# A change to a kernel

A Trainium2 kernel in raw Bass. Each change is traced through the code before it is run; then its result is given, and at the end why.

## The inputs

The reference program's inputs, by name, type and shape:

~~~text
x: float32 [3125, 128]
src: int32 [103125]
dst: int32 [103125]
edge_type_8: int32 [103125]
edge_weight: float32 [103125]
L0_gnn_V: float32 [4, 128, 128]
L0_gnn_w_comp: float32 [8, 4]
L0_gnn_loop_w: float32 [128, 128]
L0_gnn_bias: float32 [128]
L0_gnn_ffn_w: float32 [128, 128]
L0_gnn_ffn_b: float32 [128]
L0_gnn_ln_g: float32 [128]
L0_gnn_ln_b: float32 [128]
L1_gnn_Wq1: float32 [128, 128]
L1_gnn_bq1: float32 [128]
L1_gnn_Wk1: float32 [128, 128]
L1_gnn_bk1: float32 [128]
L1_gnn_Wv1: float32 [128, 128]
L1_gnn_bv1: float32 [128]
L1_gnn_Ws1: float32 [128, 128]
L1_gnn_bs1: float32 [128]
L1_gnn_Wq2: float32 [128, 128]
L1_gnn_bq2: float32 [128]
L1_gnn_Wk2: float32 [128, 128]
L1_gnn_bk2: float32 [128]
L1_gnn_Wv2: float32 [128, 128]
L1_gnn_bv2: float32 [128]
L1_gnn_Ws2: float32 [128, 128]
L1_gnn_bs2: float32 [128]
~~~

## The kernel

This version passes the check below. Parts that the changes do not touch are left out, as marked.

~~~python
from contextlib import ExitStack
import concourse.bass as bass
from concourse import mybir
F32 = mybir.dt.float32
BF16 = mybir.dt.bfloat16
I32 = mybir.dt.int32
U32 = mybir.dt.uint32
ALU = mybir.AluOpType
ACT = mybir.ActivationFunctionType
AX = mybir.AxisListType
NODES, EDGES, D = 3125, 103125, 128
RELS, BASES = 8, 4
HEADS, HD = 2, 64
T = 25
R = NODES // T
# ... lines 16 to 21 left out
CW = 500
CH = 7
# ... lines 24 to 29 left out
class Steps:
    def __init__(self, eng, sem, done=0):
        self.eng, self.sem, self.done = eng, sem, done
    def __call__(self, ins):
        ins.then_inc(self.sem, 1)
        self.done = self.done + 1
        self.eng.wait_ge(self.sem, self.done)
def is_int(t):
    return isinstance(t, int)
def inside(t):
    return not is_int(t) or 0 <= t < T
def half(t, par):
    if is_int(t):
        return t // 2
    return (t - par) // 2
# ... lines 45 to 51 stand in the diff
        def dram(name, shape, dt):
            return nc.dram_tensor(name, shape, dt, kind="Internal").ap()
        m = {
            "rel_table": dram("rel_table", (RELS * NODES, D), F32),
# ... lines 56 to 98 stand in the diff
        def sb(name, shape, dt):
            return ctx.enter_context(nc.sbuf_tensor(name, shape, dt))
        def sem(name):
            return ctx.enter_context(nc.semaphore(name))
        x, xT, eye, ones, ps = m["x"], m["xT"], m["eye"], m["ones"], m["ps"]
        V = sb("V", [128, BASES, D], F32)
        comp = sb("comp", [128, RELS * BASES], F32)
        W = sb("W", [128, RELS, D], F32)
        rows = sb("rel_rows", [R, 2, RELS, D], F32)
        si = sb("src_int", [R, EC], I32)
        di = sb("dst_int", [R, EC], I32)
        dn = sb("dst_next", [R, SLOTS], I32)
        ti = sb("type_int", [R, EC], I32)
# ... lines 112 to 125 left out
        x_in, w_in, e_in, n_in = sem("x_in"), sem("w_in"), sem("e_in"), sem("n_in")
        const, dve, sent = sem("const"), sem("dve_p"), sem("sent")
        xt_ps, xt_ok, w_ok = sem("xt_ps"), sem("xt_ok"), sem("w_ok")
        rel_ps, rel_a, rel_v = sem("rel_ps"), sem("rel_a"), sem("rel_v")
        rel_out = [sem("rel_out0"), sem("rel_out1")]
        rec_ok, src_ok, pad_ok, cnt_ok, cnt_ps = sem("rec_ok"), sem("src_ok"), sem("pad_ok"), sem("cnt_ok"), sem("cnt_ps")
        block = ctx.enter_context(nc.Block())
        groups = [(g, min(4, T - g)) for g in range(0, T, 4)]
        @block.sync
        def _(sp):
            sp.dma_start(x[:, :, :], a["x"].rearrange("(t p) f -> p t f", p=R)).then_inc(x_in, 16)
            sp.dma_start(di[:, :], a["dst"].rearrange("(p n) -> p n", n=EC)).then_inc(e_in, 16)
            sp.dma_start(dn[0:R - 1, :], a["dst"].rearrange("(p n) -> p n", n=EC)[1:R, 0:SLOTS]).then_inc(e_in, 16)
            sp.dma_start(V[:, :, :], a["L0_gnn_V"].rearrange("b i o -> i b o")).then_inc(w_in, 16)
            sp.dma_start(comp[:, :], a["L0_gnn_w_comp"].rearrange("r b -> (r b)").partition_broadcast(128)).then_inc(w_in, 16)
# ... lines 141 to 151 left out
            for t in range(T):
                sp.wait_ge(rel_a, t + 1)
                sp.wait_ge(rel_v, t + 1)
                sp.dma_start(table[:, t], rows[:, t % 2]).then_inc(rel_out[t % 2], 16)
# ... lines 156 to 159 left out
        def _(pool):
            nc.gpsimd.iota(m["iota"][:, :], pattern=[[1, 128]], base=0, channel_multiplier=0,
                           allow_small_or_imprecise_dtypes=True).then_inc(const, 1)
            nc.gpsimd.memset(ones[:, :], 1.0).then_inc(const, 1)
            pool.wait_ge(const, 2)
            nc.gpsimd.affine_select(out=eye[:, :], in_=ones[:, :], compare_op=ALU.is_equal, fill=0.0, base=0,
                                    pattern=[[-1, 128]], channel_multiplier=1).then_inc(const, 1)
        @block.tensor
        def _(pe):
            pe.wait_ge(x_in, 16)
            pe.wait_ge(const, 3)
            for n, (g, k) in enumerate(groups):
                if n >= 2:
                    pe.wait_ge(xt_ok, n - 1)
                for i in range(k):
                    last = nc.tensor.transpose(ps[n % 2][0:128, i * R:(i + 1) * R], x[:, g + i, :], eye[0:R, 0:R])
                last.then_inc(xt_ps, 1)
            pe.wait_ge(cnt_ok, 1)
            nc.tensor.matmul(ps[2][:, 0:T + 4], ones[0:R, 0:128], count[:, :], start=True, stop=True).then_inc(cnt_ps, 1)
            pe.wait_ge(w_ok, 1)
            pe.wait_ge(xt_ok, len(groups))
            for t in range(T):
                if t >= 2:
                    pe.wait_ge(rel_a, t - 1)
                    pe.wait_ge(rel_v, t - 1)
                for h in range(2):
                    last = nc.tensor.matmul(ps[4 + 2 * (t % 2) + h][0:R, :], xT[:, t * R:(t + 1) * R],
                                            W[:, 4 * h:4 * h + 4, :], start=True, stop=True)
                last.then_inc(rel_ps, 1)
        @block.scalar
        def _(act):
            for n, (g, k) in enumerate(groups):
                act.wait_ge(xt_ps, n + 1)
                nc.scalar.copy(xT[:, g * R:(g + k) * R], ps[n % 2][:, 0:k * R]).then_inc(xt_ok, 1)
            for t in range(T):
                act.wait_ge(rel_ps, t + 1)
                if t >= 2:
                    act.wait_ge(rel_out[t % 2], 16 * (t // 2))
                nc.scalar.copy(rows[:, t % 2, 0:4, :], ps[4 + 2 * (t % 2)][0:R, :].rearrange("p (r f) -> p r f", f=D)).then_inc(rel_a, 1)
        @block.vector
        def _(v):
# ... lines 201 to 246 left out
            then(V_.tensor_scalar(m["flag"][:, :], bad[:, 0:1], 0.0, None, ALU.is_gt))
# ... lines 248 to 252 left out
def message(nc, a, m):
    ctx = ExitStack()
    with ctx:
        def sb(name, shape, dt):
            return ctx.enter_context(nc.sbuf_tensor(name, shape, dt))
        def sem(name):
            return ctx.enter_context(nc.semaphore(name))
        h, xT, eye, ones, iota, starts, ps = (m[k] for k in ("h", "xT", "eye", "ones", "iota", "starts", "ps"))
# ... lines 261 to 283 left out
        bias = [sb(f"bias{i}", [128, NODES], F32) for i in range(2)]
# ... lines 285 to 287 left out
        psA, psS, psC, psT, psK = ps[0:2], ps[2], ps[3:5], ps[5:7], ps[7]
        const, w_in, dve, gps = sem("m_const"), sem("m_w_in"), sem("dve_m"), sem("pool_m")
# ... lines 290 to 296 left out
        c_ps, c_ok, t_ps, ln_ok, masked, bias_ok = (sem("c_ps"), sem("c_ok"), sem("t_ps"), sem("ln_ok"), sem("masked"),
# ... lines 298 to 300 left out
        cw = widths()
        block = ctx.enter_context(nc.Block())
        @block.gpsimd
        def _(pool):
# ... lines 305 to 357 left out
        def _(sp):
            sp.dma_start(loopw[:, 0:D], a["L0_gnn_loop_w"]).then_inc(w_in, 16)
            sp.dma_start(lbias[:, 0:D], a["L0_gnn_bias"].rearrange("(a n) -> a n", a=1)).then_inc(w_in, 16)
            sp.wait_ge(const, 2)
            def step(t, par):
                v = t - 2
                if inside(v):
                    sp.wait_ge(bias_ok, (v + 1) * CH)
                    sp.dma_start(m["bias"][bass.ds(v, 1), :, :].rearrange("a p n -> (a p) n"), bias[par][:, :]).then_inc(out_ok[par], 16)
            pipeline_loop(sp, step)
            sp.wait_ge(out_ok[0], 16 * ((T + 1) // 2))
            sp.wait_ge(out_ok[1], 16 * (T // 2))
        @block.vector
        def _(v_):
# ... lines 372 to 461 left out
        def _(pe):
# ... lines 463 to 510 left out
        def _(act):
            def step(t, par):
# ... lines 513 to 521 left out
                if inside(v):
# ... lines 523 to 532 left out
                    for j in range(CH):
# ... lines 534 to 537 left out
                        nc.scalar.activation(lns[(par + j) % 2][:, 0:cw[j]], psT[(par + j) % 2][0:R, 0:cw[j]], ACT.Ln,
                                             bias=tiny[0:R, :]).then_inc(ln_ok, 1)
            act.wait_ge(const, 2)
            pipeline_loop(act, step)
def message_any(nc, a, m):
    ctx = ExitStack()
    with ctx:
        def sb(name, shape, dt):
            return ctx.enter_context(nc.sbuf_tensor(f"{name}_any", shape, dt))
        def sem(name):
            return ctx.enter_context(nc.semaphore(f"{name}_any"))
        h, xT, ones, iota, ps = (m[k] for k in ("h", "xT", "ones", "iota", "ps"))
# ... lines 550 to 552 left out
        cur = sb("edge_now", [128, 4], F32)
        at = sb("rel_at", [128, 1], U32)
# ... lines 555 to 565 left out
        rows = sb("bias_rows", [128, NODES], F32)
# ... lines 567 to 570 left out
        cw = widths()
        SUMS = BLOCKS + 2
        CHAIN = 4 * BLOCKS + 3
        block = ctx.enter_context(nc.Block())
        @block.sync
        def _(sp):
            n = 128 * BLOCKS
            sp.dma_start(edges[:, :, :], m["records"][0:n, :].rearrange("(p n) c -> p n c", p=128)).then_inc(z["w_in"], 16)
            sp.dma_start(lohi[:, :, :], m["sources"][0:n, :].rearrange("(p n) c -> p n c", p=128)).then_inc(z["w_in"], 16)
            sp.dma_start(loopw[:, :], a["L0_gnn_loop_w"]).then_inc(z["w_in"], 16)
            sp.dma_start(lbias[:, :], a["L0_gnn_bias"].rearrange("(a n) -> a n", a=1)).then_inc(z["w_in"], 16)
            with sp.Fori(0, BLOCKS) as b:
                sp.wait_ge(z["g_in"], (b + 1) * 16)
                sp.dma_start(m["messages"][bass.ds(b, 1), :, :].rearrange("a p f -> (a p) f"), G[:, :]).then_inc(z["stored"], 16)
            sp.wait_ge(z["stored"], 16 * (BLOCKS + 1))
            with sp.Fori(0, T) as t:
                with sp.Fori(0, BLOCKS) as b:
                    sp.wait_ge(z["summed"], t * SUMS + b + 1)
                    sp.dma_start(G[:, :], m["messages"][bass.ds(b, 1), :, :].rearrange("a p f -> (a p) f")).then_inc(z["m_in"], 16)
                sp.wait_ge(z["dve"], 1 + (t + 1) * CHAIN)
                sp.dma_start(m["bias"][bass.ds(t, 1), :, :].rearrange("a p n -> (a p) n"), rows[:, :]).then_inc(z["bias_out"], 16)
            sp.wait_ge(z["bias_out"], 16 * (T + 1))
        @block.gpsimd
        def _(pool):
            nc.gpsimd.iota(every[:, :], pattern=[[1, NODES]], base=0, channel_multiplier=0,
                           allow_small_or_imprecise_dtypes=True).then_inc(z["iota_ok"], 1)
            nc.gpsimd.memset(spare[:, :], 0.0).then_inc(z["settled"], 1)
            with pool.Fori(0, BLOCKS) as b:
                pool.wait_ge(z["at_ok"], b + 1)
                pool.wait_ge(z["settled"], b + 1)
                nc.gpsimd.tensor_tensor(spare[:, :], spare[:, :], spare[:, :], ALU.add).then_inc(z["settled"], 1)
                nc.gpsimd.indirect_dma_start(out=G[:, :], out_offset=None, in_=m["rel_table"],
                                             in_offset=bass.IndirectOffsetOnAxis(ap=at[:, :], axis=0)).then_inc(z["g_in"], 16)
        @block.scalar
        def _(act):
            with act.Fori(0, T) as t:
                act.wait_ge(z["dve"], 1 + t * CHAIN)
                nc.scalar.copy(xt[:, :], xT[:, bass.ds(t * R, R)]).then_inc(z["xt_ok"], 1)
                act.wait_ge(z["summed"], (t + 1) * SUMS)
                for j in range(CH):
                    last = nc.scalar.activation(lns[:, CW * j:CW * j + cw[j]], ps[j][0:R, 0:cw[j]], ACT.Ln, bias=tiny[0:R, :])
                last.then_inc(z["ln_ok"], 1)
        @block.tensor
        def _(pe):
            pe.wait_ge(z["w_in"], 64)
# ... lines 616 to 634 left out
        def _(v):
# ... lines 636 to 640 left out
            v.wait_ge(z["w_in"], 64)
            v.wait_ge(z["iota_ok"], 1)
            V.scalar_tensor_tensor(srcs[:, :, 0], lohi[:, :, 1], float(R), lohi[:, :, 0], ALU.mult, ALU.add).then_inc(z["dve"], 1)
# ... lines 644 to 646 left out
            with v.Fori(0, BLOCKS) as b:
                v.wait_ge(z["stored"], (b + 1) * 16)
                V.tensor_copy(at[:, :], edges[:, bass.ds(b, 1), 0:1].rearrange("p a c -> p (a c)")).then_inc(z["at_ok"], 1)
# ... lines 650 to 678 left out
def first_norms(nc, a, m):
    ctx = ExitStack()
    with ctx:
        def sb(name, shape, dt):
            return ctx.enter_context(nc.sbuf_tensor(name, shape, dt))
        def sem(name):
            return ctx.enter_context(nc.semaphore(name))
        x, xT, h, eye, ones, ps = m["x"], m["xT"], m["h"], m["eye"], m["ones"], m["ps"]
        ffn = sb("ffn", [D, D], F32)
        ffnT = sb("ffnT", [D, D], F32)
        ffnb = sb("ffn_b", [1, D], F32)
        gain = sb("ln_g", [R, D], F32)
        shift = sb("ln_b", [R, D], F32)
        hT = [sb(f"hT{i}", [D, 4 * R], F32) for i in range(2)]
        y = [sb(f"y{i}", [R, 4, D], F32) for i in range(2)]
        stats = sb("stats", [R, 4, 6], F32)
        mean = sb("mean", [R, 4, 2], F32)
        rstd = sb("rstd", [R, 4, 1], F32)
        half_power = sb("minus_half", [R, 4, 1], F32)
# ... lines 698 to 703 stand in the diff
        def _(sp):
            sp.dma_start(ffn[:, :], a["L0_gnn_ffn_w"]).then_inc(w_in, 16)
# ... lines 706 to 711 stand in the diff
            for n in range(2 * len(groups)):
                k = groups[n // 2][1]
                pool.wait_ge(asked, n + 1)
                pool.wait_ge(rooted, 1)
                nc.gpsimd.tensor_tensor(rstd[:, 0:k, :], rstd[:, 0:k, :], half_power[:, 0:k, :], ALU.pow).then_inc(rooted, 1)
        @block.tensor
        def _(pe):
            def turn_h(n):
                g, k = groups[n]
                if n >= 2:
                    pe.wait_ge(h_ok, n - 1)
                for i in range(k):
                    last = nc.tensor.transpose(ps[n % 2][:, i * R:(i + 1) * R], h[:, g + i, :], eye[0:R, 0:R])
                last.then_inc(h_ps, 1)
            def turn_x(n):
                g, k = groups[n]
                pe.wait_ge(x_ok, n + 1)
# ... lines 729 to 732 left out
                last.then_inc(t_ps, 1)
            turn_h(0)
            pe.wait_ge(w_in, 64)
            nc.tensor.transpose(ps[6][:, 0:D], ffn[:, :], eye[:, :]).then_inc(f_ps, 1)
# ... lines 737 to 752 left out
        def _(act):
            def turn(n):
                g, k = groups[n]
                act.wait_ge(t_ps, n + 1)
                nc.scalar.copy(xT[:, g * R:(g + k) * R], ps[4 + n % 2][:, 0:k * R]).then_inc(t_ok, 1)
            act.wait_ge(f_ps, 1)
            nc.scalar.copy(ffnT[:, :], ps[6][:, 0:D]).then_inc(f_ok, 1)
            for n, (g, k) in enumerate(groups):
                act.wait_ge(h_ps, n + 1)
                if n >= 2:
                    act.wait_ge(y_ps, n - 1)
                nc.scalar.copy(hT[n % 2][:, 0:k * R], ps[n % 2][:, 0:k * R]).then_inc(h_ok, 1)
                if n >= 2:
                    turn(n - 2)
            for n in range(len(groups) - 2, len(groups)):
                turn(n)
        @block.vector
        def _(v):
            then = Steps(v, dve)
            V = nc.vector
            v.wait_ge(w_in, 64)
            for n, (g, k) in enumerate(groups):
                b = y[n % 2][:, 0:k, :]
                xs = x[:, g:g + k, :]
                v.wait_ge(y_ps, n + 1)
                V.tensor_tensor(b, ps[2 + n % 2][0:R, 0:k * D].rearrange("p (t f) -> p t f", f=D), xs, ALU.add).then_inc(y_ok, 1)
                v.wait_ge(y_ok, n + 1)
                then(norm_rows(V, then, b, b, stats, mean, rstd, k, 1.0e-8, asked, lambda: v.wait_ge(rooted, 2 * n + 2)))
                then(V.tensor_tensor(b, b, gain[:, :].unsqueeze(1).to_broadcast([R, k, D]), ALU.mult))
                then(V.tensor_tensor(b, b, shift[:, :].unsqueeze(1).to_broadcast([R, k, D]), ALU.add))
                then(V.tensor_tensor(b, b, xs, ALU.add))
                norm_rows(V, then, xs, b, stats, mean, rstd, k, 1.0e-5, asked,
                          lambda: v.wait_ge(rooted, 2 * n + 3)).then_inc(x_ok, 1)
                v.wait_ge(x_ok, n + 1)
def norm_rows(V, then, to, rows, stats, mean, rstd, k, eps, asked, root, spare=None):
    for i in range(k):
        last = V.bn_stats(stats[:, i, :], rows[:, i, :])
    then(last)
    if spare is not None:
        V.memset(spare, 0.0).then_inc(then.sem, 1)
        then.done = then.done + 1
    for i in range(k):
        last = V.bn_aggr(mean[:, i, :], stats[:, i, :])
    then(last)
    V.tensor_scalar_add(rstd[:, 0:k, :], mean[:, 0:k, 1:2], eps).then_inc(asked, 1)
    root()
    for i in range(k):
        last = V.tensor_scalar(to[:, i, :], rows[:, i, :], mean[:, i, 0:1], rstd[:, i, :], ALU.subtract, ALU.mult)
    return last
def conv(nc, a, m, layer, out):
    ctx = ExitStack()
    with ctx:
        def sb(name, shape, dt):
# ... lines 806 to 820 stand in the diff
        PT = [sb(f"weightsT{i}", [R, CW], F32) for i in range(4)]
        mx = [sb(f"chunk_max{i}", [R, HEADS, CH], F32) for i in range(2)]
        top = sb("top", [R, HEADS], F32)
# ... lines 824 to 839 stand in the diff
        psS, psT, psO = ps[0:4], ps[4:6], ps[6:8]
# ... lines 841 to 846 stand in the diff
        block = ctx.enter_context(nc.Block())
        def chunk_out(eng, u, i):
            if i in ON_V:
                wait(eng, z["pt"], u * len(ON_V) + (on_v[i] + 1))
            else:
# ... lines 852 to 861 stand in the diff
                if inside(t):
# ... lines 863 to 868 stand in the diff
            pipeline_loop(sp, step)
            if layer == 2:
                sp.wait_ge(out_ok[0], 16 * ((T + 1) // 2))
                sp.wait_ge(out_ok[1], 16 * (T // 2))
        @block.gpsimd
        def _(pool):
            nc.gpsimd.memset(half_power[:, :, :], -0.5)
# ... lines 876 to 886 stand in the diff
                    nc.gpsimd.tensor_copy(x_now[par][:, :], inT[:, bass.ds((t - 2) * R, R)]).then_inc(z["x_cur"], 1)
                if layer == 2 and inside(t - 2):
                    pool.wait_ge(z["asked"], t - 1)
                    nc.gpsimd.tensor_tensor(rstd[:, :, :], rstd[:, :, :], half_power[:, :, :], ALU.pow).then_inc(z["rooted"], 1)
# ... lines 891 to 904 stand in the diff
                for i in range(k):
                    to = ps[4 + n % 2][0:R, i * D:(i + 1) * D]
                    nc.tensor.matmul(to, ones[0:1, 0:R], bv[:, :], start=True, stop=False)
# ... lines 908 to 914 stand in the diff
                hd, c = i // CH, i % CH
                chunk_out(pe, u, i)
                to = psO[up][0:HD + 1, R * hd:R * (hd + 1)]
                for b in range(cw[c] // R):
                    last = nc.tensor.matmul(to, vals[:, 4 * c + b, hd, :], PT[(2 * up + i) % 4][:, b * R:(b + 1) * R],
                                            start=(c == 0 and b == 0), stop=(c == CH - 1 and b == 0))
# ... lines 921 to 932 stand in the diff
                    for hd_s in range(HEADS):
                        if inside(t):
                            scores(t, par, j, hd_s)
                        if j == 0 and inside(w):
                            product(w, par, NT - 2 + hd_s)
                        if not inside(u):
                            continue
                        for i in TURN[j][hd_s]:
                            hd, c = i // CH, i % CH
                            if c in (0, EXP_AT):
                                pe.wait_ge(z["exp_ok"], u * 4 + (2 * hd + 1 + (c > 0)))
                            if i >= 2:
                                chunk_out(pe, u, i - 2)
# ... lines 946 to 951 left out
                            last.then_inc(z["t_ps"], 1)
# ... lines 953 to 955 left out
                                product(u, up, i - 2)
                    if j == 2 and inside(w):
                        pe.wait_ge(z["ot_ok"], w + 1)
                        pe.wait_ge(z["x_cur"], w + 1)
                        for hd in range(HEADS):
                            nc.tensor.transpose(psO[par][0:R, 256 + 128 * hd:256 + 128 * hd + HD + 1], OT[par][:, hd, :],
                                                       eye[0:HD + 1, 0:HD + 1])
                        to = psO[par][0:R, 0:D]
                        nc.tensor.matmul(to, ones[0:1, 0:R], bs[:, :], start=True, stop=False)
                        nc.tensor.matmul(to, x_now[par][:, :], W["s"][:, :], start=False, stop=True).then_inc(z["o_ps"], 1)
                    if layer == 1 and j == 5 and inside(w):
                        pe.wait_ge(z["rows_ok"], w + 1)
                        nc.tensor.transpose(psO[par][:, 128:128 + R], rows[par][:, 0, :], eye[0:R, 0:R]).then_inc(z["r_ps"], 1)
# ... lines 969 to 978 stand in the diff
                    act.wait_ge(z["o_ps"], w - 1)
                nc.scalar.copy(OT[par][:, :, :], psO[par][0:HD + 1, 0:2 * R].rearrange("p (h n) -> p h n", h=HEADS)).then_inc(z["ot_ok"], 1)
            def step(t, par):
                u, up, w = t - 1, 1 - par, t - 2
                def exps(n):
                    hd, (lo, hi) = n // 2, ((0, CW * EXP_AT), (CW * EXP_AT, NODES))[n % 2]
                    part = S[up][:, hd, lo:hi]
                    nc.scalar.activation(part, part, ACT.Exp, bias=neg[up][:, hd:hd + 1]).then_inc(z["exp_ok"], 1)
                if inside(u):
                    act.wait_ge(z["neg_ok"], u + 1)
                    exps(0)
                    exps(1)
                if inside(w):
                    sums_out(w, par)
                if inside(u):
                    for i in range(NT):
                        if i in EXP_BEFORE:
                            exps(EXP_BEFORE[i])
                        if i in ON_V:
                            continue
                        c = i % CH
                        act.wait_ge(z["t_ps"], u * NT + (i + 1))
# ... lines 1001 to 1021 stand in the diff
            def finish(w, par, then):
                v.wait_ge(z["o_ps"], w + 1)
                O = psO[par][0:R, 256:512].rearrange("p (h f) -> p h f", h=HEADS)
                then(V.tensor_scalar_max(den[:, :, :], O[:, :, HD:HD + 1], 1.0e-30))
                V.tensor_copy(skip[:, :], psO[par][0:R, 0:D])
                then(V.reciprocal(den[:, :, :], den[:, :, :]))
                if layer == 2 and (not is_int(w) or w >= 2):
                    v.wait_ge(out_ok[par], half(w, par) * 16)
                for hd in range(HEADS):
                    last = V.scalar_tensor_tensor(rows[par][:, 0, HD * hd:HD * (hd + 1)], O[:, hd, 0:HD], den[:, hd, :],
                                                  skip[:, HD * hd:HD * (hd + 1)], ALU.mult, ALU.add)
                last.then_inc(z["fin_ok"], 1)
                v.wait_ge(z["fin_ok"], w + 1)
                r = rows[par]
# ... lines 1036 to 1042 stand in the diff
            CHAIN = 2 if layer == 1 else 6
            def step(t, par):
                u, up, w = t - 1, 1 - par, t - 2
                then = Steps(v, z["dve"], w * CHAIN if not is_int(w) else CHAIN * max(0, w))
                if inside(t):
                    v.wait_ge(b_in[par], (half(t, par) + 1) * 16)
                    if not is_int(t) or t >= 2:
                        v.wait_ge(z["t_ps"], (t - 1) * NT)
                        v.wait_ge(z["neg_ok"], t - 1)
                for j in range(CH):
                    if inside(t):
                        v.wait_ge(z["carried"], t * CH + j) if not is_int(t) or t * CH + j > 0 else None
                        v.wait_ge(z["qk"], (t * CH + (j + 1)) * 2)
                        V.memset(spare[:, :], 0.0).then_inc(z["carried"], 1)
                        for hd in range(HEADS):
                            lo, hi = CW * j, CW * j + cw[j]
                            V.tensor_tensor_reduce(S[par][:, hd, lo:hi], psS[2 * ((par + j) % 2) + hd][0:R, 0:cw[j]],
                                                   bias[par][0:R, lo:hi], 1.0, FLOOR, ALU.add, ALU.max,
                                                   mx[par][:, hd, j:j + 1]).then_inc(z["masked"], 1)
                    if inside(u):
                        for i in TURN[j][0] + TURN[j][1]:
                            if i in ON_V:
                                c = i % CH
                                v.wait_ge(z["t_ps"], u * NT + (i + 1))
                                if i >= 4 or not is_int(u) or u >= 1:
                                    v.wait_ge(z["pv_ok"], u * NT + (i - 3))
                                V.tensor_copy(PT[(2 * up + i) % 4][:, 0:cw[c]], psT[i % 2][0:R, 0:cw[c]]).then_inc(z["pt"], 1)
                    if j == 3 and inside(w):
                        finish(w, par, then)
                if inside(t):
                    v.wait_ge(z["masked"], (t + 1) * NT)
                    wait(v, z["neg_ok"], t)
                    V.tensor_reduce(top[:, :], mx[par][:, :, :], AX.X, ALU.max).then_inc(z["dve2"], 1)
                    v.wait_ge(z["dve2"], t + 1)
                    if not is_int(t) or t >= 2:
                        v.wait_ge(z["exp_ok"], (t - 1) * 4)
                    V.tensor_scalar_mul(neg[par][:, :], top[:, :], -1.0).then_inc(z["neg_ok"], 1)
# ... lines 1080 to 1096 left out
~~~

## The check

Each version is built for the chip and then run in the instruction-level simulator with its race detector on. The run must end, and the outputs must be finite and agree with the reference within bounds. A version can fail by a data race, a semaphore race, a deadlock, NaN or inf, wrong values, a read of memory that it has not written, or a refusal by the build. The simulator fills memory that was never written with NaN and refuses most reads of bytes that still belong to an earlier tile.

## Change 1, to the kernel above

~~~diff
--- before.py
+++ after.py
@@ -45,7 +45,7 @@
 def wait(eng, sem, value):
     if not is_int(value) or value > 0:
         eng.wait_ge(sem, value)
-def build(nc, a, out, stop_after=None):
+def build(nc, a, out):
     ctx = ExitStack()
     with ctx:
         ctx.enter_context(nc.allow_non_contiguous_dma(reason="small transposed rows"))
@@ -56,43 +56,35 @@
             "records": dram("records", (EDGES + PAD, 3), F32),
             "sources": dram("sources", (EDGES + PAD, 2), F32),
             "messages": dram("messages", (BLOCKS, 128, D), F32),
+            "x1": dram("x1", (NODES, D), F32),
             "bias": dram("bias", (T, 128, NODES), F32),
         }
         kept = ExitStack()
         with kept:
             def sb(name, shape, dt):
                 return kept.enter_context(nc.sbuf_tensor(name, shape, dt))
-            m["x"] = sb("x_rows", [R, T, D], F32)
-            m["xT"] = sb("xT", [128, NODES], F32)
-            m["h"] = sb("h_rows", [R, T, D], F32)
-            m["hT"] = sb("hT", [128, NODES], F32)
             m["eye"] = sb("eye", [128, 128], F32)
             m["ones"] = sb("ones", [128, 128], F32)
-            m["starts"] = sb("starts", [128, T + 2], F32)
-            m["flag"] = sb("flag", [1, 1], I32)
-            m["iota"] = sb("iota", [128, 128], F32)
+            m["xT"] = sb("xT", [128, NODES], F32)
             m["ps"] = [kept.enter_context(nc.psum_tensor(f"ps{i}", [128, 512], F32)) for i in range(8)]
-            prepare(nc, a, m)
-            irregular = nc.values_load(m["flag"][0:1, 0:1], min_val=0, max_val=1)
-            with nc.If(irregular):
-                message_any(nc, a, m)
-            with nc.Else():
-                message(nc, a, m)
-            first_norms(nc, a, m)
-            if stop_after == "x1":
-                dump(nc, m["x"], out)
-                return
+            with ExitStack() as first:
+                def sb1(name, shape, dt):
+                    return first.enter_context(nc.sbuf_tensor(name, shape, dt))
+                m["x"] = sb1("x_rows", [R, T, D], F32)
+                m["h"] = sb1("h_rows", [R, T, D], F32)
+                m["starts"] = sb1("starts", [128, T + 2], F32)
+                m["flag"] = sb1("flag", [1, 1], I32)
+                m["iota"] = sb1("iota", [128, 128], F32)
+                prepare(nc, a, m)
+                irregular = nc.values_load(m["flag"][0:1, 0:1], min_val=0, max_val=1)
+                with nc.If(irregular):
+                    message_any(nc, a, m)
+                with nc.Else():
+                    message(nc, a, m)
+                first_norms(nc, a, m)
+            m["hT"] = sb("hT", [128, NODES], F32)
             conv(nc, a, m, 1, None)
-            if stop_after == "h":
-                dump(nc, m["h"], out)
-                return
             conv(nc, a, m, 2, out)
-def dump(nc, rows, out):
-    with nc.semaphore("dumped") as s, nc.Block() as block:
-        @block.sync
-        def _(sp):
-            sp.dma_start(out.rearrange("(t p) f -> p t f", p=R), rows[:, :, :]).then_inc(s, 16)
-            sp.wait_ge(s, 16)
 def prepare(nc, a, m):
     ctx = ExitStack()
     with ctx:
@@ -698,6 +690,7 @@
         w_in, dve, f_ps, f_ok, h_ps, h_ok, y_ps, y_ok, x_ok, t_ps, t_ok, asked, rooted = (
             sem("f_" + n) for n in ("w_in", "dve", "ffn_ps", "ffn_ok", "h_ps", "h_ok", "y_ps", "y_ok", "x_ok", "t_ps", "t_ok",
                                     "asked", "rooted"))
+        kept = sem("f_kept")
         groups = [(g, min(4, T - g)) for g in range(0, T, 4)]
         block = ctx.enter_context(nc.Block())
         @block.sync
@@ -706,6 +699,10 @@
             sp.dma_start(ffnb[:, :], a["L0_gnn_ffn_b"].rearrange("(a n) -> a n", a=1)).then_inc(w_in, 16)
             sp.dma_start(gain[:, :], a["L0_gnn_ln_g"].partition_broadcast(R)).then_inc(w_in, 16)
             sp.dma_start(shift[:, :], a["L0_gnn_ln_b"].partition_broadcast(R)).then_inc(w_in, 16)
+            for n, (g, k) in enumerate(groups):
+                sp.wait_ge(x_ok, n + 1)
+                sp.dma_start(m["x1"].rearrange("(t p) f -> p t f", p=R)[:, g:g + k, :], x[:, g:g + k, :]).then_inc(kept, 16)
+            sp.wait_ge(kept, 16 * len(groups))
         @block.gpsimd
         def _(pool):
             nc.gpsimd.memset(half_power[:, :, :], -0.5).then_inc(rooted, 1)
@@ -806,15 +803,20 @@
             return ctx.enter_context(nc.sbuf_tensor(f"{name}_l{layer}", shape, dt))
         def sem(name):
             return ctx.enter_context(nc.semaphore(f"{name}_l{layer}"))
-        x, eye, ones, ps = m["x"], m["eye"], m["ones"], m["ps"]
+        eye, ones, ps = m["eye"], m["ones"], m["ps"]
         inT = m["xT"] if layer == 1 else m["hT"]
-        W = {c: sb("W" + c, [D, D], F32) for c in "qkvs"}
-        bq, bk = sb("bq", [D, 1], F32), sb("bk", [D, 1], F32)
+        W = {c: sb("W" + c, [D, D], F32) for c in "qvs"}
+        Wk = sb("Wk", [D, HEADS, 2, HD], F32)
+        bq, bk = sb("bq", [D, 1], F32), sb("bk", [D, HEADS], F32)
         bv, bs = sb("bv", [1, D], F32), sb("bs", [1, D], F32)
-        qT = sb("qT", [128, NODES], F32)
-        kT = sb("kT", [128, NODES], F32)
+        qT = sb("qT", [128, NODES + R], F32)
+        kparts = sb("k_parts", [128, HEADS, 3, NODES], BF16)
+        qparts = [sb(f"q_parts{i}", [128, HEADS, 2, R], BF16) for i in range(2)]
+        q_now = sb("q_tile", [128, R], F32)
+        spare3 = sb("spare3", [R, 1], F32)
+        qhi, qsmall, qrest = sb("q_hi", [128, 1, R], BF16), sb("q_mid_lo", [128, 2, R], BF16), sb("q_rest", [128, R], F32)
+        krest = [sb(f"k_rest{i}", [128, CW], F32) for i in range(2)]
         vals = sb("values", [R, T, HEADS, HD + 1], F32)
-        q_now = [sb(f"q_tile{i}", [128, R], F32) for i in range(2)]
         x_now = [sb(f"in_tile{i}", [128, R], F32) for i in range(2)]
         bias = [sb(f"bias_rows{i}", [128, NODES], F32) for i in range(2)]
         S = [sb(f"scores{i}", [R, HEADS, NODES], F32) for i in range(2)]
@@ -824,16 +826,19 @@
         neg = [sb(f"neg_max{i}", [R, HEADS], F32) for i in range(2)]
         den = sb("sum", [R, HEADS, 1], F32)
         rows = [sb(f"rows{i}", [R, 1, D], F32) for i in range(2)]
+        x_old = [sb(f"x_rows{i}", [R, 1, D], F32) for i in range(2)]
         skip = sb("skip", [R, D], F32)
         OT = [sb(f"sumsT{i}", [HD + 1, HEADS, R], F32) for i in range(2)]
         stats, mean, rstd = sb("stats", [R, 1, 6], F32), sb("mean", [R, 1, 2], F32), sb("rstd", [R, 1, 1], F32)
         half_power = sb("minus_half", [R, 1, 1], F32)
         spare, spare2 = sb("spare", [R, 1], F32), sb("spare2", [R, 1], F32)
-        names = ("w_in", "dve", "q_ps", "q_ok", "k_ok", "v_ps", "v_ok", "cur", "qk", "masked", "neg_ok", "exp_ok", "t_ps", "pa_ok",
+        names = ("w_in", "dve", "q_ps", "q_ok", "k_ok", "v_ps", "v_ok", "qk", "masked", "neg_ok", "exp_ok", "t_ps", "pa_ok",
                  "pv_ok", "pt", "skip_ok", "rows_ok", "r_ps", "r_ok", "one", "fin_ok", "dve2", "asked",
-                 "rooted", "carried", "ot_ok", "o_ps", "x_cur")
+                 "rooted", "carried", "ot_ok", "o_ps", "x_cur", "q_laid", "kk_ps", "khi_ok",
+                 "krest_ok", "kmid_ok", "pool")
         z = {n: sem(n) for n in names}
         b_in = [sem("b_in0"), sem("b_in1")]
+        x_in = [sem("x_rows_in0"), sem("x_rows_in1")]
         out_ok = [sem("rows_out0"), sem("rows_out1")]
         groups = [(g, min(4, T - g)) for g in range(0, T, 4)]
         cw = widths()
@@ -841,6 +846,9 @@
         ON_V = (1, 4, 7, 10, 13)
         NT = HEADS * CH
         TURN = [((), ()), ((0,), (1,)), ((2,), (3,)), ((4,), (5,)), ((6,), (7, 8)), ((9,), (10, 11)), ((12,), (13,))]
+        W_IN = 16 * 10
+        KU = CH * HEADS
+        Q_STEPS = 6
         EXP_BEFORE = {3: 2, 6: 3}
         EXP_AT = 3
         on_v = [sum(c < i for c in ON_V) for i in range(NT + 1)]
@@ -852,10 +860,12 @@
                 wait(eng, z["pa_ok"], u * (NT - len(ON_V)) + (i - on_v[i] + 1))
         @block.sync
         def _(sp):
-            for c in "qkvs":
+            for c in "qvs":
                 sp.dma_start(W[c][:, :], a[f"L1_gnn_W{c}{layer}"]).then_inc(z["w_in"], 16)
-            for b, c in ((bq, "q"), (bk, "k")):
-                sp.dma_start(b[:, :], a[f"L1_gnn_b{c}{layer}"].rearrange("(n a) -> n a", a=1)).then_inc(z["w_in"], 16)
+            for i in range(2):
+                sp.dma_start(Wk[:, :, i, :], a[f"L1_gnn_Wk{layer}"].rearrange("f (h c) -> f h c", h=HEADS)).then_inc(z["w_in"], 16)
+                sp.dma_start(bk[HD * i:HD * (i + 1), :], a[f"L1_gnn_bk{layer}"].rearrange("(h c) -> c h", h=HEADS)).then_inc(z["w_in"], 16)
+            sp.dma_start(bq[:, :], a[f"L1_gnn_bq{layer}"].rearrange("(n a) -> n a", a=1)).then_inc(z["w_in"], 16)
             for b, c in ((bv, "v"), (bs, "s")):
                 sp.dma_start(b[:, :], a[f"L1_gnn_b{c}{layer}"].rearrange("(a n) -> a n", a=1)).then_inc(z["w_in"], 16)
             def step(t, par):
@@ -863,6 +873,10 @@
                     if not is_int(t) or t >= 2:
                         sp.wait_ge(z["masked"], (t - 1) * NT)
                     sp.dma_start(bias[par][:, :], m["bias"][bass.ds(t, 1), :, :].rearrange("a p n -> (a p) n")).then_inc(b_in[par], 16)
+                if layer == 2 and inside(t):
+                    if not is_int(t) or t >= 2:
+                        sp.wait_ge(z["asked"], t - 1)
+                    sp.dma_start(x_old[par][:, 0, :], m["x1"][bass.ds(t * R, R), :]).then_inc(x_in[par], 16)
                 if layer == 2 and inside(t - 2):
                     sp.wait_ge(z["rows_ok"], t - 1)
                     sp.dma_start(out[bass.ds((t - 2) * R, R), :], rows[par][:, 0, :]).then_inc(out_ok[par], 16)
@@ -876,11 +890,22 @@
             nc.gpsimd.memset(vals[:, :, :, HD:HD + 1], 1.0).then_inc(z["one"], 1)
             pool.wait_ge(z["one"], 1)
             pool.wait_ge(z["q_ok"], CH)
+            def split_q(t):
+                pq = Steps(pool, z["pool"], t * Q_STEPS)
+                if not is_int(t) or t >= 1:
+                    pool.wait_ge(z["pool"], t * Q_STEPS)
+                    pool.wait_ge(z["q_laid"], t)
+                nc.gpsimd.tensor_tensor(spare3[:, :], half_power[:, 0, :], half_power[:, 0, :], ALU.mult).then_inc(z["pool"], 1)
+                pq.done = pq.done + 1
+                pq(nc.gpsimd.tensor_copy(q_now[:, :], qT[:, bass.ds(t * R, R)]))
+                pq(nc.gpsimd.tensor_tensor(qhi[:, 0, :], q_now[:, :], ones[:, 0:R], ALU.mult))
+                pq(nc.gpsimd.tensor_tensor(qrest[:, :], q_now[:, :], qhi[:, 0, :], ALU.subtract))
+                pq(nc.gpsimd.tensor_tensor(qsmall[:, 0, :], qrest[:, :], ones[:, 0:R], ALU.mult))
+                nc.gpsimd.tensor_tensor(qsmall[:, 1, :], qrest[:, :], qsmall[:, 0, :], ALU.subtract).then_inc(z["pool"], 1)
+            split_q(0)
             def step(t, par):
-                if inside(t):
-                    if not is_int(t) or t >= 2:
-                        pool.wait_ge(z["qk"], (t - 1) * NT)
-                    nc.gpsimd.tensor_copy(q_now[par][:, :], qT[:, bass.ds(t * R, R)]).then_inc(z["cur"], 1)
+                if inside(t + 1):
+                    split_q(t + 1)
                 if inside(t - 2):
                     if not is_int(t) or t >= 4:
                         pool.wait_ge(z["o_ps"], t - 3)
@@ -891,14 +916,15 @@
             pipeline_loop(pool, step)
         @block.tensor
         def _(pe):
-            pe.wait_ge(z["w_in"], 128)
+            pe.wait_ge(z["w_in"], W_IN)
             for j in range(CH):
                 if j >= 2:
                     pe.wait_ge(z["q_ok"], j - 1)
-                    pe.wait_ge(z["k_ok"], j - 1)
-                for c, b in (("q", 0), ("k", 2)):
-                    last = nc.tensor.matmul(ps[b + j % 2][:, 0:cw[j]], W[c][:, :], inT[:, CW * j:CW * j + cw[j]], start=True, stop=True)
-                last.then_inc(z["q_ps"], 1)
+                    pe.wait_ge(z["krest_ok"], 2 * j - 2)
+                nc.tensor.matmul(ps[j % 2][:, 0:cw[j]], W["q"][:, :], inT[:, CW * j:CW * j + cw[j]], start=True, stop=True).then_inc(z["q_ps"], 1)
+                for hd in range(HEADS):
+                    nc.tensor.matmul(ps[(2, 3, 6, 7)[(2 * j + hd) % 4]][:, 0:cw[j]], Wk[:, hd, :, :].rearrange("f i c -> f (i c)"),
+                                     inT[:, CW * j:CW * j + cw[j]], start=True, stop=True).then_inc(z["kk_ps"], 1)
             for n, (g, k) in enumerate(groups):
                 if n >= 2:
                     pe.wait_ge(z["v_ok"], n - 1)
@@ -908,7 +934,7 @@
                     last = nc.tensor.matmul(to, inT[:, (g + i) * R:(g + i + 1) * R], W["v"][:, :], start=False, stop=True)
                 last.then_inc(z["v_ps"], 1)
             pe.wait_ge(z["q_ok"], CH)
-            pe.wait_ge(z["k_ok"], CH)
+            pe.wait_ge(z["k_ok"], KU)
             pe.wait_ge(z["v_ok"], len(groups))
             pe.wait_ge(z["one"], 1)
             def product(u, up, i):
@@ -921,12 +947,13 @@
                 last.then_inc(z["pv_ok"], 1)
             def scores(t, par, j, hd):
                 if j == 0 and hd == 0:
-                    pe.wait_ge(z["cur"], t + 1)
+                    pe.wait_ge(z["q_laid"], t + 1)
                 if not is_int(t) or t * CH + j >= 2:
                     pe.wait_ge(z["masked"], (t * CH + (j - 2)) * 2 + (hd + 1))
-                lo, hi = HD * hd, HD * (hd + 1)
-                nc.tensor.matmul(psS[2 * ((par + j) % 2) + hd][0:R, 0:cw[j]], q_now[par][lo:hi, :],
-                                 kT[lo:hi, CW * j:CW * j + cw[j]], start=True, stop=True).then_inc(z["qk"], 1)
+                for i, (q, k) in enumerate(((0, 0), (0, 1), (1, 2))):
+                    last = nc.tensor.matmul(psS[2 * ((par + j) % 2) + hd][0:R, 0:cw[j]], qparts[par][:, hd, q, :],
+                                            kparts[:, hd, k, CW * j:CW * j + cw[j]], start=(i == 0), stop=(i == 2))
+                last.then_inc(z["qk"], 1)
             def step(t, par):
                 u, up, w = t - 1, 1 - par, t - 2
                 for j in range(CH):
@@ -969,10 +996,28 @@
             pipeline_loop(pe, step)
         @block.scalar
         def _(act):
-            act.wait_ge(z["w_in"], 128)
-            for j in range(CH):
-                act.wait_ge(z["q_ps"], j + 1)
-                nc.scalar.activation(kT[:, CW * j:CW * j + cw[j]], ps[2 + j % 2][:, 0:cw[j]], ACT.Identity, bias=bk[:, :]).then_inc(z["k_ok"], 1)
+            act.wait_ge(z["w_in"], W_IN)
+            def k_mid(n):
+                j, hd = n // 2, n % 2
+                act.wait_ge(z["krest_ok"], n + 1)
+                nc.scalar.copy(kparts[:, hd, 1, CW * j:CW * j + cw[j]], krest[n % 2][:, 0:cw[j]]).then_inc(z["kmid_ok"], 1)
+            for n in range(KU):
+                j, hd = n // 2, n % 2
+                act.wait_ge(z["kk_ps"], n + 1)
+                nc.scalar.activation(kparts[:, hd, 0, CW * j:CW * j + cw[j]], ps[(2, 3, 6, 7)[n % 4]][:, 0:cw[j]], ACT.Identity,
+                                     bias=bk[:, hd:hd + 1]).then_inc(z["khi_ok"], 1)
+                if n >= 1:
+                    k_mid(n - 1)
+            k_mid(KU - 1)
+            def lay_q(t, par):
+                act.wait_ge(z["pool"], (t + 1) * Q_STEPS)
+                if not is_int(t) or t >= 2:
+                    act.wait_ge(z["qk"], (t - 1) * NT)
+                for hd in range(HEADS):
+                    own, other = slice(HD * hd, HD * (hd + 1)), slice(HD * (1 - hd), HD * (2 - hd))
+                    nc.scalar.copy(qparts[par][own, hd, :, :], qhi[own, :, :].to_broadcast([HD, 2, R]))
+                    last = nc.scalar.copy(qparts[par][other, hd, :, :], qsmall[own, :, :])
+                last.then_inc(z["q_laid"], 1)
             def sums_out(w, par):
                 act.wait_ge(z["pv_ok"], (w + 1) * NT)
                 if not is_int(w) or w >= 2:
@@ -1001,21 +1046,46 @@
                         if i >= 4 or not is_int(u) or u >= 1:
                             act.wait_ge(z["pv_ok"], u * NT + (i - 3))
                         nc.scalar.copy(PT[(2 * up + i) % 4][:, 0:cw[c]], psT[i % 2][0:R, 0:cw[c]]).then_inc(z["pa_ok"], 1)
+                        if i == 9:
+                            if inside(t + 1):
+                                lay_q(t + 1, 1 - par)
                         if layer == 1 and i == 12 and inside(w):
                             turned(w, par)
                 elif layer == 1 and inside(w):
                     turned(w, par)
+                if is_int(t) and t == 0:
+                    lay_q(1, 1)
             def turned(w, par):
                 act.wait_ge(z["r_ps"], w + 1)
                 nc.scalar.copy(m["hT"][:, bass.ds(w * R, R)], psO[par][:, 128:128 + R]).then_inc(z["r_ok"], 1)
+            lay_q(0, 0)
             pipeline_loop(act, step)
         @block.vector
         def _(v):
             V = nc.vector
-            v.wait_ge(z["w_in"], 128)
-            for j in range(CH):
+            V.memset(qT[:, NODES:NODES + R], 0.0)
+            v.wait_ge(z["w_in"], W_IN)
+            def k_low(n):
+                j, hd = n // 2, n % 2
+                own, other = slice(HD * hd, HD * (hd + 1)), slice(HD * (1 - hd), HD * (2 - hd))
+                at = slice(CW * j, CW * j + cw[j])
+                V.tensor_copy(kparts[other, hd, 2, at], kparts[other, hd, 0, at])
+                v.wait_ge(z["kmid_ok"], n + 1)
+                V.tensor_tensor(kparts[own, hd, 2, at], krest[n % 2][own, 0:cw[j]], kparts[own, hd, 1, at], ALU.subtract).then_inc(z["k_ok"], 1)
+            for n in range(KU):
+                j, hd = n // 2, n % 2
+                v.wait_ge(z["khi_ok"], n + 1)
+                if n >= 2:
+                    v.wait_ge(z["k_ok"], n - 1)
+                V.scalar_tensor_tensor(krest[n % 2][:, 0:cw[j]], ps[(2, 3, 6, 7)[n % 4]][:, 0:cw[j]], bk[:, hd:hd + 1],
+                                       kparts[:, hd, 0, CW * j:CW * j + cw[j]], ALU.add, ALU.subtract).then_inc(z["krest_ok"], 1)
+                if n >= 1:
+                    k_low(n - 1)
+                if hd == 1:
+                    continue
                 v.wait_ge(z["q_ps"], j + 1)
                 V.tensor_scalar(qT[:, CW * j:CW * j + cw[j]], ps[j % 2][:, 0:cw[j]], bq[:, :], float(HD) ** -0.5, ALU.add, ALU.mult).then_inc(z["q_ok"], 1)
+            k_low(KU - 1)
             for n, (g, k) in enumerate(groups):
                 v.wait_ge(z["v_ps"], n + 1)
                 V.tensor_copy(vals[:, g:g + k, :, 0:HD], ps[4 + n % 2][0:R, 0:k * D].rearrange("p (t h f) -> p t h f", h=HEADS, f=HD)).then_inc(z["v_ok"], 1)
@@ -1036,7 +1106,8 @@
                 if layer == 1:
                     V.tensor_scalar_max(r[:, :, :], r[:, :, :], 0.0).then_inc(z["rows_ok"], 1)
                 else:
-                    then(V.tensor_tensor(r[:, :, :], r[:, :, :], x[:, bass.ds(w, 1), :], ALU.add))
+                    v.wait_ge(x_in[par], (half(w, par) + 1) * 16)
+                    then(V.tensor_tensor(r[:, :, :], r[:, :, :], x_old[par][:, :, :], ALU.add))
                     norm_rows(V, then, r, r, stats, mean, rstd, 1, 1.0e-5, z["asked"],
                               lambda: v.wait_ge(z["rooted"], w + 1), spare2[:, :]).then_inc(z["rows_ok"], 1)
                 v.wait_ge(z["rows_ok"], w + 1)
~~~

### Trace

1. The hunks in order.
   - `build` drops `stop_after` and `dump`.
   - A DRAM `x1` is added. `x`, `h`, `starts`, `flag` and `iota` move to a stack `first` that closes before conv, and `hT` is allocated after it.
   - `first_norms` gains semaphore `kept` and seven stores of `x` to `x1`.
   - conv's K becomes `Wk`, `bk`, `krest`, and bf16 `kparts` with three slots. `kk` units use PSUM banks 2, 3, 6 and 7.
   - Pool gains `split_q`, ACT gains `lay_q`, and scores become three bf16 matmuls.
   - SP streams `x_old` in layer 2, and `finish` reads it.

2. Lifetime. Is anything in `first` used after it closes? Conv took `x` only for the residual add, now `x_old`. Every printed name list in `prepare`, `message`, `message_any` and `first_norms` omits `m["hT"]`; parts of `prepare` are left out. The stacks close in order: `first` closes before `hT` opens. The late DMA read of `x` is closed by `sp.wait_ge(kept, 16 * len(groups))` inside the block.

3. `x1` contents. The store for group n follows `sp.wait_ge(x_ok, n + 1)`, which the last normalise of that group increments. Vector writes only rows g..g+k per group, so later trips leave the stored rows alone: n=0 takes tiles 0..3, n=6 takes tile 24. Row t*125+p of `x1` is `x[p, t]`, and conv loads `m["x1"][bass.ds(t * R, R), :]` into partition p. These match. Seven stores share `kept`, but only the full 112 is waited for, so partial counts cannot mislead.

4. Space in conv, per partition: fixed 512+512+12500+12500=26024; `kparts` 37500; `qparts` 2000; `qT` 13000; small q buffers about 1750; `krest` 4000; `vals` 13000; `x_now` 1000; `bias` 25000; `S` 50000; `PT` 8000; rows, `x_old`, skip and OT about 4560; weights and biases about 3600. The total is near 190000 against about 208 KiB (212992), well clear. `qhi` is 250 bytes, so without rounding an fp32 tensor after it could start off 4 bytes; allocator rounding is not printed, and no verdict can rest on it.

5. Weight count. SP issues 3 + 2 + 2 + 1 + 2 = 10 loads, and `W_IN = 16 * 10`. PE, ACT and Vector all wait for it. `Wk[:, hd]` viewed as `f (i c)` has 128 columns, so the product for head hd appears on partitions 0-63 and again on 64-127. `bk` is filled on both halves.

6. K pipeline banks. Unit n uses bank (2,3,6,7)[n%4]. At j=2, PE waits `krest_ok` 2 before units 4 and 5. Unit 4 needs unit 0 evacuated and unit 5 needs unit 1; both are covered. At j=6 the wait is 10, covering units 0..9, and units 12 and 13 reuse 8 and 9. ACT's read comes before Vector's through `v.wait_ge(z["khi_ok"], n + 1)`, so the two engines do not read one bank together. The Trainium skill's PSUM page makes even read against read a collision; here ACT's next unit is in another bank.

7. K pipeline buffers. Vector n=0: krest(0), q(0). n=1: krest(1), k_low(0), which waits `kmid_ok` 1. ACT issues khi(0), khi(1), then k_mid(0) on `krest_ok` 1. No cycle. At n=2 Vector rewrites `krest[0]` after `k_ok` 1, which comes after k_low(0) and so after k_mid(0)'s read. Vector's own write-then-read of `krest` is ordered by `kmid_ok`, which follows `krest_ok`. That matters, since the skill's VectorE page says DRAIN does not protect such a pair. The last k_low(13) waits `kmid_ok` 14, given by `k_mid(KU - 1)`. The `continue` for hd 1 falls after k_low, so none is lost.

8. Operands. `krest` takes PSUM plus SBUF bf16, one PSUM tensor. In k_low both SBUF inputs start at the same partition (`own`), so the differing-quadrant hang is not met. ACT copies `qsmall[own]` to `other`: starts are 0 and 64, one start per operand. Matmul operands are both bf16, output fp32, 500 columns or fewer.

9. Arithmetic. Slot 0 of `kparts` is hi/hi, slot 1 mid/mid, slot 2 lo on own and hi on other. `qparts` slot 0 is qhi on own and qmid on other; slot 1 is qhi and qlow. Pairs (0,0), (0,1), (1,2) sum qhi·khi + qmid·khi + qhi·kmid + qmid·kmid + qhi·klo + qlow·khi. The omitted terms are near fp32 rounding. The start flag is only on i=0 and each group has its bank alone, so accumulation holds.

10. `split_q` counts. One filler with an increment, four `pq` steps, one final increment: six, equal to `Q_STEPS`. The waits inside are t*6+2 to t*6+5, so each read follows its write. The filler reads `half_power`, set before the `one` wait. `qhi` and `qsmall` are rewritten only after `q_laid` >= t, that is after lay_q(t-1); `q_now` and `qrest` after `pool` >= 6t.

11. `lay_q` trips. lay_q(0,0) waits `pool` 6. At t=0, lay_q(1,1) waits 12 from Pool's step 0, whose split needs `q_laid` 1. At t=1, i=9 (not in `ON_V`) lays 2 into buffer 0 after `qk` 14, all scores of tile 0. In a middle step t it waits `qk` t*14, finished in PE's step t-1. PE's step t needs `q_laid` t+1, given in ACT's step t-1. No loop closes, as Pool's earlier waits on `asked` and `o_ps` belong to earlier steps of PE and Vector.

12. The end. `pipeline_loop` is left out. Should step 24 be symbolic, split_q(25) reads columns 3125..3249 of `qT`; is that memory unwritten? `V.memset(qT[:, NODES:NODES + R], 0.0)` precedes all `q_ok` increments on the FIFO Vector queue, and Pool waits `q_ok` 7. Should it be static, `inside(25)` is false on Pool and ACT alike. Both cases balance.

13. Bank handover into the main loop. Banks 0-3 and 6-7 pass to psS and psO only after `q_ok` 7 and `k_ok` 14, and `k_ok` implies both PSUM readers of every unit are done. Banks 4-5 wait for `v_ok`.

14. `x_old`. SP's load t waits `asked` t-1, raised after Vector's add for tile t-2 was waited for by `then`. `finish` waits `x_in[par]` (half+1)*16: tile 24 waits 208, thirteen loads. On SP the bias load of step t goes out before this wait, and Vector's step t supplies `asked`, so no cycle arises. The chain count in layer 2 stays six.

15. Weighing. No fault stands. The riskiest new access is ACT's rewrite of `qparts` under PE's scores, closed by `act.wait_ge(z["qk"], (t - 1) * NT)`. The residual risks are allocator alignment after `qhi`, and unseen builder checks. The forecast is that the version passes.

Verdict before the run: it passes the check (chance of passing: 83 in 100).

### Result

The version passed the check.

## Why change 1 passed

A near version failed with a data race:

~~~text
RaceCondition: Serialization hazard (Pool instruction with Q7 core 0 reading SBUF partitions 64-79 then Pool instruction with Q7 core 4 reading SBUF partitions 64-79): the earlier instruction is Pool instruction #1098 and engine Pool is only synchronized with Pool instructions through #1090 when the current instruction issues; two Q7 cores both reading, or both writing, the same 16 SBUF partitions at the same time can corrupt data and hang the Pool engine (seen on trn2 hardware). Make the Pool engine wait for the earlier instruction's completion before it issues the current one.
Earlier instruction:
[cut]
~~~

From that version to this one (the hunks that bear on the fault; 4 others are left out):

~~~diff
--- before.py
+++ after.py
@@ -891,26 +891,20 @@
             pool.wait_ge(z["one"], 1)
             pool.wait_ge(z["q_ok"], CH)
-            def split_q(t, par):
+            def split_q(t):
                 pq = Steps(pool, z["pool"], t * Q_STEPS)
                 if not is_int(t) or t >= 1:
                     pool.wait_ge(z["pool"], t * Q_STEPS)
+                    pool.wait_ge(z["q_laid"], t)
                 nc.gpsimd.tensor_tensor(spare3[:, :], half_power[:, 0, :], half_power[:, 0, :], ALU.mult).then_inc(z["pool"], 1)
                 pq.done = pq.done + 1
                 pq(nc.gpsimd.tensor_copy(q_now[:, :], qT[:, bass.ds(t * R, R)]))
-                pq(nc.gpsimd.tensor_tensor(qhi[:, :], q_now[:, :], ones[:, 0:R], ALU.mult))
-                pq(nc.gpsimd.tensor_tensor(qrest[:, :], q_now[:, :], qhi[:, :], ALU.subtract))
-                pq(nc.gpsimd.tensor_tensor(qmid[:, :], qrest[:, :], ones[:, 0:R], ALU.mult))
-                for hd in range(HEADS):
-                    own, other = slice(HD * hd, HD * (hd + 1)), slice(HD * (1 - hd), HD * (2 - hd))
-                    nc.gpsimd.tensor_tensor(qparts[par][other, hd, 1, :], qrest[own, :], qmid[own, :], ALU.subtract)
-                    nc.gpsimd.tensor_copy(qparts[par][other, hd, 0, :], qmid[own, :])
-                    for i in range(2):
-                        last = nc.gpsimd.tensor_copy(qparts[par][own, hd, i, :], qhi[own, :])
-                last.then_inc(z["pool"], 1)
+                pq(nc.gpsimd.tensor_tensor(qhi[:, 0, :], q_now[:, :], ones[:, 0:R], ALU.mult))
+                pq(nc.gpsimd.tensor_tensor(qrest[:, :], q_now[:, :], qhi[:, 0, :], ALU.subtract))
+                pq(nc.gpsimd.tensor_tensor(qsmall[:, 0, :], qrest[:, :], ones[:, 0:R], ALU.mult))
+                nc.gpsimd.tensor_tensor(qsmall[:, 1, :], qrest[:, :], qsmall[:, 0, :], ALU.subtract).then_inc(z["pool"], 1)
+            split_q(0)
             def step(t, par):
-                if inside(t):
-                    if not is_int(t) or t >= 2:
-                        pool.wait_ge(z["qk"], (t - 1) * NT)
-                    split_q(t, par)
+                if inside(t + 1):
+                    split_q(t + 1)
                 if inside(t - 2):
                     if not is_int(t) or t >= 4:
@@ -1016,4 +1010,13 @@
                     k_mid(n - 1)
             k_mid(KU - 1)
+            def lay_q(t, par):
+                act.wait_ge(z["pool"], (t + 1) * Q_STEPS)
+                if not is_int(t) or t >= 2:
+                    act.wait_ge(z["qk"], (t - 1) * NT)
+                for hd in range(HEADS):
+                    own, other = slice(HD * hd, HD * (hd + 1)), slice(HD * (1 - hd), HD * (2 - hd))
+                    nc.scalar.copy(qparts[par][own, hd, :, :], qhi[own, :, :].to_broadcast([HD, 2, R]))
+                    last = nc.scalar.copy(qparts[par][other, hd, :, :], qsmall[own, :, :])
+                last.then_inc(z["q_laid"], 1)
             def sums_out(w, par):
                 act.wait_ge(z["pv_ok"], (w + 1) * NT)
~~~

The riskiest place is `split_q`: its last Pool instruction is not waited for before Pool's next work in the same step, such as the `x_now` copy. It holds because every operand in `split_q`, and in the `x_now` copy and the `pow` that follow it, starts at partition 0, as in `nc.gpsimd.tensor_tensor(qsmall[:, 1, :], qrest[:, :], qsmall[:, 0, :], ALU.subtract)`. Each Q7 core therefore meets the same 16 partitions in both instructions.

The near version ended `split_q` with eight unwaited half-width instructions. For hd = 1, `qhi[own, :]` starts at partition 64, so core 0 reads 64-79. A following full-width Pool instruction makes core 4 read them, which is the pair of cores in the message. Synchronisation only through #1090, with #1098 eight later, fits the `qmid` step followed by the last of those copies. The later partner is likely the `x_now` copy or the layer 2 `pow`, since the message is cut.

This version moves the half-width work to ACT in `lay_q`. The rule that two cores must not read the same 16 partitions unsynchronised comes from the message. The Trainium skill's GPSIMD page supplies the basis, that consecutive Pool instructions are no barrier between the cores.

The trace in hindsight. Step 10's counts recompute: six increments, with waits 6t+2 to 6t+5. Step 11 rightly cleared the `q_laid` handshake, and step 9's products match the printed slots. The main risk was not checked: step 8 looked at start partitions for Vector and ACT only, and no step asked which Q7 core serves which partitions when a Pool instruction is left unwaited. Step 12 rested on the left-out `pipeline_loop` and covered both cases; step 4 left allocator alignment after `qhi` open. The pass shows that neither that alignment nor a builder check made this check fail; no chip run is shown.

To carry over. When Pool instructions are added or moved, list each operand's start partition and check that unwaited neighbours give every 16 partitions to the same Q7 core.
